# A change to a kernel

A Trainium2 kernel in raw Bass. Each change is traced through the code before it is run; then its result is given, and at the end why.

## The inputs

From the reference program:

~~~python
kernel_name = 'mk_decoder_preln_d1_seqx_r4_b1fb13'
~~~

The reference program's inputs, by name, type and shape:

~~~text
x: float32 [16, 128, 512]
ctx_2048: float32 [16, 128, 512]
mask_BxS2_ik0: int32 [16, 128]
L0_attn_Wqkv: float32 [512, 1536]
L0_attn_bqkv: float32 [1536]
L0_attn_Wo: float32 [512, 512]
L0_attn_bo: float32 [512]
L0_xattn_Wq: float32 [512, 512]
L0_xattn_bq: float32 [512]
L0_xattn_Wk: float32 [512, 512]
L0_xattn_bk: float32 [512]
L0_xattn_Wv: float32 [512, 512]
L0_xattn_bv: float32 [512]
L0_xattn_Wo: float32 [512, 512]
L0_xattn_bo: float32 [512]
L0_xattn_ln_gamma: float32 [512]
L0_xattn_ln_beta: float32 [512]
L0_xattn_residual_scale: float32 []
L0_ffn_gate_weight: float32 [64, 512]
L0_ffn_Wg: float32 [64, 352, 512]
L0_ffn_Wu: float32 [64, 352, 512]
L0_ffn_Wd: float32 [64, 512, 352]
L0_ffn_Sg: float32 [704, 512]
L0_ffn_Su: float32 [704, 512]
L0_ffn_Sd: float32 [512, 704]
~~~

## The kernel

This version passes the check below. Parts that the changes do not touch are left out, as marked.

~~~python
import concourse.bass as bass
from concourse import mybir
import math
from contextlib import ExitStack
F32 = mybir.dt.float32
F32R = mybir.dt.float32r
BF16 = mybir.dt.bfloat16
I32 = mybir.dt.int32
U32 = mybir.dt.uint32
ALU = mybir.AluOpType
ACT = mybir.ActivationFunctionType
AX = mybir.AxisListType.X
P = 128
BATCH, SEQ, H = 16, 128, 512
T = BATCH * SEQ
KC = H // P
NH, HD = 16, 32
HPC = P // HD
SCALE = float(HD) ** -0.5
LN_EPS = 1e-5
LANES = 2
E, TOPK, GROUPS, TOPG = 64, 6, 8, 3
# ... lines 23 to 44 left out
    pieces = []
# ... lines 46 to 55 left out
        self.eng, self.sem, self.n = eng, sem, 0
    def link(self, ins):
        self.n += 1
        ins.then_inc(self.sem, 1)
        self.eng.wait_ge(self.sem, self.n)
XQ = 4
# ... lines 62 to 65 left out
    ex = [[("x", t) for t in range(b, 2 * XQ, 2)] for b in range(2)]
# ... lines 67 to 78 left out
def self_phase(nc, x_in, pieces, bqkv, bo, out_x, stage, ident, ahead):
    with ExitStack() as ctx:
        def sb(name, shape, dt=F32):
            return ctx.enter_context(nc.sbuf_tensor("s_" + name, shape, dt))
# ... lines 83 to 85 left out
        def sem(name):
            sems.append(nc.alloc_semaphore("s_" + name))
            return sems[-1]
        def ring(make, name, n, *a):
            return [make(f"{name}{b}", *a) for b in range(n)]
# ... lines 91 to 95 left out
        bias_v = sb("bias_v", [P, H])
        bias_out = sb("bias_out", [P, H])
        minus_half = sb("minus_half", [P, 1])
# ... lines 99 to 102 left out
        x_sb = ring(sb, "x", 3, [P, H])
        xn = ring(sb, "xn", 2, [P, H])
        stats = ring(sb, "stats", 2, [P, 6])
        mv = ring(sb, "mv", 2, [P, 2])
        rstd = ring(sb, "rstd", 2, [P, 1])
        xT = ring(lambda n, *a: [sb(n + "_hi", *a), sb(n + "_lo", *a)], "xT", 2, [P, KC, W], F32R)
        qkT = ring(sb, "qkT", 2, [P, 2 * KC, W])
        v_sb = ring(sb, "v", 2, [P, H])
# ... lines 111 to 117 left out
        attn = sb("attn", [P, H])
# ... lines 119 to 122 left out
        pj = ring(pb, "pj", 2)
        sc = ring(pb, "sc", HPC)
        ex = ring(pb, "ex", 2)
        s_vec = sem("vec_loaded")
        s_const = sem("const_ready")
        s_ident = sem("ident_ready")
        s_stage = [sem(f"stage_loaded{n}") for n in range(STAGES)]
        s_hi, s_lo = sem("weight_hi"), sem("weight_lo")
# ... lines 131 to 133 left out
        s_rstd = sem("rstd_ready")
        s_xn = sem("xn_ready")
        s_xt = sem("xnT_in_psum")
        s_xh = sem("xT_hi_ready")
        s_pj = sem("projection_in_psum")
        s_pr = ring(sem, "projection_read", 2)
        s_er = ring(sem, "exchange_read", 2)
# ... lines 141 to 148 left out
        s_pv = sem("pv_in_psum")
        s_ah = sem("attnT_hi_ready")
        s_al = sem("attnT_lo_ready")
# ... lines 152 to 158 left out
        def bank_of(use):
            return proj_use[use] % 2
        def filled(use):
            return proj_use[use] + 1
        def emptied(use):
            return proj_use[use] // 2 + 1
        def ex_of(t):
            return t % 2 if t < 2 * XQ else 0
        def exchanged(b, use):
            return ex_use[b][use] + 1
# ... lines 169 to 181 left out
            def load_xr(t):
                if t >= 2:
                    sp.wait_ge(s_xb, t - 1)
                sp.dma_start(xr[t % 2][:], x_in[t * P:(t + 1) * P, :]).then_inc(s_xr[t % 2], 16)
            def store(t):
                sp.wait_ge(s_pr[bank_of(("o", t))], emptied(("o", t)))
                sp.dma_start(out_x[t * P:(t + 1) * P, :], x1[t % 2][:]).then_inc(s_st[t % 2], 16)
# ... lines 189 to 235 left out
            def residual(t):
                pool.wait_ge(s_xr[t % 2], 16 * (t // 2 + 1))
                if t >= 2:
                    pool.wait_ge(s_pr[bank_of(("o", t - 2))], emptied(("o", t - 2)))
                pool.tensor_tensor(xb[t % 2][:], xr[t % 2][:], bias_out[:], ALU.add).then_inc(s_xb, 1)
            def attn_lo(t):
                pool.wait_ge(s_ah, t + 1)
                if t:
                    pool.wait_ge(s_pj, filled(("o", t - 1)))
                pool.tensor_tensor(aT[1][:].rearrange("p c s -> p (c s)"), attn[:],
                                   aT[0][:].rearrange("p c s -> p (c s)").bitcast(F32), ALU.subtract).then_inc(s_al, 1)
# ... lines 247 to 272 left out
            def x_hi(t):
                act.wait_ge(s_xt, t + 1)
                act.activation(xT[t // XQ % 2][0][:, :, t % XQ * P:(t % XQ + 1) * P],
                               ex[ex_of(t)][:].rearrange("p (k s) -> p k s", k=KC), ACT.Copy).then_inc(s_xh, 1)
# ... lines 277 to 283 left out
            def exps(t, j):
                act.wait_ge(s_max, HPC * t + j + 1)
                for c in range(KC):
                    ins = act.activation(prb[:, j, c, :], prb[:, j, c, :], ACT.Exp, bias=nmax[:, j, c:c + 1])
                ins.then_inc(s_exp, 1)
# ... lines 289 to 298 left out
            def attn_hi(t):
                act.wait_ge(s_er[0], exchanged(0, ("pv", t)))
                if t:
                    act.wait_ge(s_pj, filled(("o", t - 1)))
                act.activation(aT[0][:].rearrange("p c s -> p (c s)"), attn[:], ACT.Copy).then_inc(s_ah, 1)
# ... lines 304 to 347 left out
            def norm_stats(t):
                dve.wait_ge(s_x[t % 3], 16 * (t // 3 + 1))
                link(dve.bn_stats(stats[t % 2][:], x_sb[t % 3][:]))
                dve.memset(scratch[:], 0.0)
                dve.bn_aggr(mv[t % 2][:], stats[t % 2][:]).then_inc(s_var, 1)
            def normed(t):
                dve.wait_ge(s_rstd, t + 1)
                if t >= 2:
                    dve.wait_ge(s_xt, t - 1)
                dve.tensor_scalar(xn[t % 2][:], x_sb[t % 3][:], mv[t % 2][:, 0:1], rstd[t % 2][:, 0:1], ALU.subtract,
                                  ALU.mult).then_inc(s_xn, 1)
# ... lines 359 to 443 left out
        def _(pe):
# ... lines 445 to 448 left out
            def exchange(b, use):
                if ex_use[b][use]:
                    pe.wait_ge(s_er[b], ex_use[b][use])
                return ex[b][:]
# ... lines 453 to 527 left out
            for t in range(BATCH):
# ... lines 529 to 547 left out
                if t:
                    if t == 1:
                        pe.wait_ge(s_lo, 4 * KC)
                    project_out(t - 1)
# ... lines 552 to 560 stand in the diff
    if n >= QUADS:
# ... lines 562 to 566 left out
def cross_fresh(t):
    q, r = divmod(t, XQ)
    if q + 1 >= QUADS:
        return []
    return [XQ * (q + 1) + s for s in ((0,), (1, 2), (3,), ())[r]]
def cross_context(t):
    q, r = divmod(t, XQ)
    if q + 2 >= QUADS:
        return []
# ... lines 576 to 589 stand in the diff
    for t in range(BATCH + DRAIN):
        units = cross_units(t)
        proj += units[0:2]
# ... lines 593 to 607 stand in the diff
            ex[1] += [("sum", t)]
    return {u: n for n, u in enumerate(proj)}, [{u: n for n, u in enumerate(e)} for e in ex]
def cross_phase(nc, x_in, ctx_in, pieces, vecs, out_x, stage, loaded_before, route, ident):
    with ExitStack() as ctx:
        def sb(name, shape, dt=F32):
            return ctx.enter_context(nc.sbuf_tensor("c_" + name, shape, dt))
# ... lines 614 to 616 left out
        def sem(name):
            sems.append(nc.alloc_semaphore("c_" + name))
            return sems[-1]
        def ring(make, name, n, *a):
            return [make(f"{name}{b}", *a) for b in range(n)]
        proj_use, ex_use = cross_uses()
        W = XQ * P
        NG = len(CROSS_GROUPS)
        VR, XR = 6, 3
# ... lines 626 to 629 left out
        wo = [sb("wo_hi", [P, KC, H], F32R), sb("wo_lo", [P, KC, H], F32R)]
# ... lines 631 to 637 stand in the diff
        rs = sb("rs", [P, 1])
        eps_rs = sb("eps_rs", [P, 1])
        minus_half = sb("minus_half", [P, 1])
# ... lines 641 to 646 stand in the diff
        pick = sb("pick", [P, KC, HD])
        spread = sb("spread", [P, KC, HPC, HD])
# ... lines 649 to 657 left out
        x_sb = ring(sb, "x", XR, [P, H])
# ... lines 659 to 664 stand in the diff
        qT = sb("qT", [P, KC, W])
        kT = ring(sb, "kT", 2, [P, KC, W])
        v_sb = ring(sb, "v", VR, [P, H])
# ... lines 668 to 670 left out
        attn = sb("attn", [P, H])
        aT = [sb("aT_hi", [P, KC, P], F32R), sb("aT_lo", [P, KC, P], F32R)]
        xb = ring(sb, "xb", 2, [P, H])
        x3 = ring(sb, "x3", 2, [P, H])
        stats2 = sb("dstats", [P, 6])
        mv2 = sb("dmv", [P, 2])
        fac = sb("fac", [P, 1])
# ... lines 678 to 683 stand in the diff
        dlt = stage[:, 5, :]
        lneg = sb("lneg", [P, BATCH])
        lsum = sb("lsum", [P, BATCH])
        prob = ring(sb, "prob", 2, [P, PAIR, E])
# ... lines 688 to 697 left out
        posn = sb("posn", [P, PAIR, E])
        count = sb("count", [P, E])
        posk = sb("posk", [P, PAIR * TOPK])
        over = sb("over", [P, PAIR * TOPK])
# ... lines 702 to 704 left out
        lmax = sb("lmax", [E, PAIR])
# ... lines 706 to 708 left out
        pj = ring(pb, "pj", 2)
        sc = ring(pb, "sc", HPC)
        ex = ring(pb, "ex", 2)
        s_vec, s_mask = sem("vec_loaded"), sem("mask_loaded")
        s_bk, s_bq, s_bv = sem("bias_k_loaded"), sem("bias_q_loaded"), sem("bias_v_loaded")
        s_bqs = sem("bias_q_scaled")
        s_const = sem("const_ready")
        s_stage = [sem(f"stage_loaded{n}") for n in range(STAGES)]
        s_hi, s_lo = sem("weight_hi"), sem("weight_lo")
# ... lines 718 to 721 left out
        s_var, s_rstd, s_xn = sem("var_ready"), sem("rstd_ready"), sem("xn_ready")
        s_xt, s_xh, s_xl = sem("xnT_in_psum"), sem("xT_hi_ready"), sem("xT_lo_ready")
        s_ch, s_cl, s_cd = sem("ctx_hi_ready"), sem("ctx_lo_ready"), sem("ctx_lo_ready_early")
        s_pj = sem("projection_in_psum")
        s_pr = ring(sem, "projection_read", 2)
        s_er = ring(sem, "exchange_read", 2)
        s_sc, s_exp, s_clip = sem("scores_in_psum"), sem("exp_ready"), sem("scores_bounded")
        s_sum, s_rinv, s_rb = sem("sums_in_psum"), sem("rinv_ready"), sem("rinv_in_psum")
        s_pv, s_ah, s_al = sem("pv_in_psum"), sem("attnT_hi_ready"), sem("attnT_lo_ready")
        s_xb = sem("residual_ready")
        s_var2, s_fac, s_x3 = sem("delta_var_ready"), sem("delta_factor_ready"), sem("x3_ready")
        s_var3, s_rstd3, s_xf = sem("x3_var_ready"), sem("x3_rstd_ready"), sem("xf_ready")
# ... lines 734 to 740 stand in the diff
        def split_piece(n):
            t, k, _, m = pieces[n][1]
            hi, lo = (wk, wv, wq, wo, gate)[t]
            return (hi[:, k, :], lo[:, k, :]), m
        def bank_of(use):
            return proj_use[use] % 2
        def filled(use):
            return proj_use[use] + 1
        def emptied(use):
            return proj_use[use] // 2 + 1
        def exchanged(b, use):
            return ex_use[b][use] + 1
# ... lines 753 to 758 left out
        before = STAGES
# ... lines 760 to 762 left out
        def _(sp):
# ... lines 764 to 781 left out
            def load_w(n):
# ... lines 783 to 791 stand in the diff
                load_ctx(m)
            sp.dma_start(bias_k[:], vecs[1].rearrange("(c p) -> p c", p=P),
                         allow_slow_non_contiguous=True).then_inc(s_bk, 16)
            for m in range(XR):
                load_x(m)
            for n in range(before, 2 * KC):
# ... lines 798 to 804 stand in the diff
            for src, dst in zip(vecs[3:], (bias_out, gamma, beta, rs)):
                sp.dma_start(dst[:], src.partition_broadcast(P)).then_inc(s_vec, 16)
# ... lines 807 to 816 left out
            load_x(XQ + 1)
# ... lines 818 to 833 stand in the diff
            sp.dma_start(table[:, CAP - 1:CAP], last_tok[:], allow_slow_non_contiguous=True).then_inc(s_lst, 16)
            sp.wait_ge(s_lst, 16)
            for b in range(2):
                sp.wait_ge(s_st[b], 16 * BATCH // 2)
                sp.wait_ge(s_stf[b], 16 * BATCH // 2)
        @block.gpsimd
        def _(pool):
            chain = Steps(pool, s_pool)
            lk = chain.link
            lk(pool.memset(minus_half[:], -0.5))
            lk(pool.memset(eps[:], LN_EPS))
# ... lines 845 to 851 stand in the diff
                if m >= XQ:
                    pool.wait_ge(s_pj, filled(("v", m - XQ)))
                pool.tensor_tensor(cT[1][:, :, cols], ctx_at(m).rearrange("p (k s) -> p k s", k=KC),
                                   cT[0][:, :, cols].bitcast(F32), ALU.subtract).then_inc(s_cl, 1)
            def residual(t):
                pool.wait_ge(s_xr[t % 2], 16 * (t // 2 + 1))
                pool.tensor_tensor(xb[t % 2][:], xb[t % 2][:], beta[:], ALU.add).then_inc(s_xb, 1)
            def delta_factor(t):
                pool.wait_ge(s_var2, t + 1)
                lk(pool.tensor_tensor(fac[:], mv2[:, 1:2], eps_rs[:], ALU.add))
# ... lines 862 to 869 stand in the diff
                    at = t * TOPK + k
# ... lines 871 to 915 left out
            for m in range(XQ, 2 * XQ):
# ... lines 917 to 938 stand in the diff
            def split_hi(n):
# ... lines 940 to 945 left out
            def context_hi(m):
# ... lines 947 to 950 left out
                act.activation(cT[0][:, :, cols], ctx_at(m).rearrange("p (k s) -> p k s", k=KC),
                               ACT.Copy).then_inc(s_ch, 1)
            def x_hi(m):
                cols = slice(m % XQ * P, (m % XQ + 1) * P)
                act.wait_ge(s_xt, m + 1)
# ... lines 956 to 963 stand in the diff
                if kind == "q" and q:
# ... lines 965 to 967 left out
                dst, b, scale = (qT, bias_q, SCALE) if kind == "q" else (kT[q % 2], bias_k, 1.0)
                act.activation(dst[:, i, :], pj[bank_of(use)][:], ACT.Identity, bias=b[:, i:i + 1],
                               scale=scale).then_inc(s_pr[bank_of(use)], 1)
            def exps(t, j):
                act.wait_ge(s_clip, HPC * t + j + 1)
                act.activation(prT[:, j, :, :], prT[:, j, :, :], ACT.Exp,
                               scale=attend[:, t:t + 1], bias=not_bias[:, t:t + 1]).then_inc(s_exp, 1)
            def rinv_out(t):
                act.wait_ge(s_rb, t + 1)
                if t:
# ... lines 978 to 985 stand in the diff
                act.wait_ge(s_ft, t + 1)
                if t:
                    act.wait_ge(s_lg, t)
                act.activation(fT[0][:], ex[0][:].rearrange("p (k s) -> p k s", k=KC), ACT.Copy).then_inc(s_fh, 1)
            def route_exp(t):
                g = group_of(t)
# ... lines 992 to 999 stand in the diff
                context_hi(m)
            for n in range(KC, 2 * KC):
# ... lines 1002 to 1052 stand in the diff
        @block.vector
        def _(dve):
# ... lines 1055 to 1058 left out
            def split_lo(n):
                (hi, lo), m = split_piece(n)
                dve.wait_ge(s_hi, n + 1)
                dve.tensor_tensor(lo, stage[:, n % STAGES, 0:m], hi.bitcast(F32), ALU.subtract).then_inc(s_lo, 1)
            def context_lo(m):
                cols = slice(m * P, (m + 1) * P)
                dve.wait_ge(s_ch, m + 1)
# ... lines 1066 to 1072 stand in the diff
                dve.wait_ge(s_mask, 16)
                link(dve.tensor_scalar(attend[:], imask[:], 0.5, None, ALU.is_gt))
                dve.tensor_scalar(not_bias[:], attend[:], 1.0, CLIP, ALU.subtract, ALU.mult).then_inc(s_att, 1)
            def delta_eps():
                dve.wait_ge(s_const, 1)
                link(dve.reciprocal(eps_rs[:], rs[:]))
                link(dve.tensor_scalar(eps_rs[:], eps_rs[:], LN_EPS, None, ALU.mult))
            def norm_stats(m):
                dve.wait_ge(s_x[m % XR], 16 * (m // XR + 1))
# ... lines 1082 to 1104 stand in the diff
                    dve.wait_ge(s_pv, t)
                dve.tensor_scalar(prT[:, j, :, :], sc[j][:].rearrange("p (c s) -> p c s", c=KC), -CLIP, CLIP, ALU.max,
                                  ALU.min).then_inc(s_clip, 1)
            def row_sums(t):
# ... lines 1109 to 1111 left out
                dve.reciprocal(rinv[:], ex[1][:, 0:P]).then_inc(s_er[1], 1)
# ... lines 1113 to 1121 stand in the diff
                dve.tensor_tensor(dlt, pj[bank_of(use)][:], bias_out[:], ALU.add).then_inc(s_pr[bank_of(use)], 1)
                dve.wait_ge(s_pr[bank_of(use)], emptied(use))
# ... lines 1124 to 1126 left out
            def delta(t):
# ... lines 1128 to 1132 left out
                dve.scalar_tensor_tensor(x3[t % 2][:], dlt, fac[:, 0:1], xb[t % 2][:], ALU.mult, ALU.add).then_inc(s_x3, 1)
                dve.wait_ge(s_x3, t + 1)
# ... lines 1135 to 1160 stand in the diff
                step_aside()
# ... lines 1162 to 1176 left out
                link(dve.tensor_tensor(grouped, grouped, gmask[:, 0:n, :].rearrange("p t g -> p (t g)").unsqueeze(2)
                                       .broadcast_to([P, n * GROUPS, GSIZE]), ALU.mult))
            def choose_experts(g):
# ... lines 1180 to 1185 stand in the diff
                link(ins)
# ... lines 1187 to 1198 left out
                with nc.allow_low_precision(reason="zeros and a single one are summed"):
# ... lines 1200 to 1202 left out
                    ins.then_inc(s_choice, 1)
            def place_tokens(g):
                a, b = CROSS_GROUPS[g]
                n = b - a
# ... lines 1207 to 1217 stand in the diff
                link(ins)
                link(dve.tensor_reduce(posk[:, m], onehot[:, 0:n * TOPK * E].rearrange("p (a e) -> p a e", e=E), AX, ALU.add))
# ... lines 1220 to 1237 left out
                split_lo(n)
# ... lines 1239 to 1268 stand in the diff
                if 1 <= t <= BATCH:
# ... lines 1270 to 1309 stand in the diff
        @block.tensor
        def _(pe):
# ... lines 1312 to 1315 left out
            def exchange(b, use):
                if ex_use[b][use]:
                    pe.wait_ge(s_er[b], ex_use[b][use])
                return ex[b][:]
# ... lines 1320 to 1343 left out
            def scores(t):
                q, toks = t // XQ, slice(t % XQ * P, (t % XQ + 1) * P)
                if t % XQ == 0:
                    for kind in ("k", "q"):
                        for i in range(KC - 2, KC):
                            use = (kind, q, i)
# ... lines 1350 to 1355 stand in the diff
                        ins = pe.matmul(sc[j][:, c * P:(c + 1) * P], kT[q % 2][r, c, toks], qT[r, c, toks],
# ... lines 1357 to 1375 left out
            def widen(t):
# ... lines 1377 to 1379 left out
                                    start=True, stop=True)
# ... lines 1381 to 1387 stand in the diff
                ins.then_inc(s_pj, 1)
            def turn_final(t):
# ... lines 1390 to 1409 stand in the diff
                    ins = pe.matmul(out[:, (i + 1) * E:(n + 1) * E].rearrange("p (t e) -> p t e", e=E), all_ones[:],
                                    chosen[:, PAIR - n + i, :].unsqueeze(1).broadcast_to([P, n - i, E]), start=False,
                                    stop=i == n - 1)
                ins.then_inc(s_pos, 1)
# ... lines 1414 to 1424 left out
            for t in range(BATCH + DRAIN):
                units = cross_units(t)
                fresh = cross_fresh(t)
                if t < BATCH:
                    scores(t)
                if 1 <= t <= BATCH:
# ... lines 1431 to 1453 stand in the diff
                    sums(t)
# ... lines 1455 to 1467 left out
        def sb(name, shape, dt=F32):
            return ctx.enter_context(nc.sbuf_tensor("e_" + name, shape, dt))
# ... lines 1470 to 1472 left out
        def sem(name):
            sems.append(nc.alloc_semaphore("e_" + name))
            return sems[-1]
# ... lines 1476 to 1544 left out
            def store(g, b):
                e = 2 * g + b
                sp.wait_ge(s_y[0], e + 1)
                sp.wait_ge(s_y[1], e + 1)
                sp.dma_start(y_out[bass.ds(e * CAP, CAP), :].rearrange("(f p) n -> p f n", p=HALF), y_sb[b][:]
                             ).then_inc(s_st[b], 16)
# ... lines 1551 to 1824 left out
        def sb(name, shape, dt=F32):
            return ctx.enter_context(nc.sbuf_tensor("h_" + name, shape, dt))
# ... lines 1827 to 1829 left out
        def sem(name):
            sems.append(nc.alloc_semaphore("h_" + name))
            return sems[-1]
# ... lines 1833 to 1836 left out
        xf_sb = sb("xf", [P, QT, H])
# ... lines 1838 to 1848 left out
        tr, gt, up, dn = two(pb, "tr"), two(pb, "gt"), two(pb, "up"), two(pb, "dn")
        s_wh, s_wl = sem("weight_hi"), sem("weight_lo")
        s_xf = sem("xf_loaded")
# ... lines 1852 to 1864 left out
        pieces = []
# ... lines 1866 to 1883 left out
            def store(q, t):
                b = t % 2
                sp.wait_ge(s_o[b], q * (QT // 2) + t // 2 + 1)
                sp.dma_start(out[bass.ds((q * QT + t) * P, P), :], o_sb[b][:]).then_inc(s_st[b], 16)
# ... lines 1888 to 1931 left out
            def x_hi(q):
                for t in range(QT):
                    act.wait_ge(s_t, QT * q + t + 1)
                    act.activation(xT[0][:, :, t * P:(t + 1) * P], tr[t % 2][:].rearrange("p (k s) -> p k s", k=KC),
                                   ACT.Copy).then_inc(s_th, 1)
# ... lines 1937 to 1963 left out
            def x_lo(q):
                for t in range(QT):
                    cols = slice(t * P, (t + 1) * P)
                    dve.wait_ge(s_th, QT * q + t + 1)
                    dve.tensor_tensor(xT[1][:, :, cols], tr[t % 2][:].rearrange("p (k s) -> p k s", k=KC),
                                      xT[0][:, :, cols].bitcast(F32), ALU.subtract).then_inc(s_tl, 1)
# ... lines 1970 to 2081 left out
        x3 = nc.dram_tensor("x3_dram", [T, H], F32, kind="Internal").ap()
        xf = nc.dram_tensor("xf_dram", [T, H], F32, kind="Internal").ap()
        table = nc.dram_tensor("table_dram", [2 * SLOTS, 1], F32, kind="Internal").ap()
# ... lines 2085 to 2117 left out
~~~

## The check

Each version is built for the chip and then run in the instruction-level simulator with its race detector on. The run must end, and the outputs must be finite and agree with the reference within bounds. A version can fail by a data race, a semaphore race, a deadlock, NaN or inf, wrong values, a read of memory that it has not written, or a refusal by the build. The simulator fills memory that was never written with NaN and refuses most reads of bytes that still belong to an earlier tile.

## Change 1, to the kernel above

~~~diff
--- before.py
+++ after.py
@@ -552,9 +552,9 @@
                 rinv_T(t)
                 attend_v(t)
             project_out(BATCH - 1)
-CROSS_GROUPS = ((0, 2), (2, 4), (4, 6), (6, 8), (8, 10), (10, 12), (12, 14), (14, 15), (15, 16))
+CROSS_GROUPS = ((0, 1), (1, 3), (3, 5), (5, 7), (7, 9), (9, 11), (11, 13), (13, 14), (14, 15), (15, 16))
 PAIR = 2
-DRAIN = 3
+DRAIN = 4
 def cross_units(t):
     q, r = divmod(t, XQ)
     n = q + 1
@@ -576,14 +576,18 @@
     return [XQ * (q + 2) + s for s in ((), (), (0, 1), (2, 3))[r]]
 def group_steps(g):
     last = CROSS_GROUPS[g][1] - 1
-    return last + 2, last + 3
+    return last + 3, last + 4
 def scatters(t, late):
     if t >= BATCH:
-        return {16: [(12, 0, 6), (13, 0, 6)], 17: [(14, 0, 6)], 18: [(15, 0, 6)]}[t] if late else \
-            [(11, 3, 6)] if t == BATCH else []
-    half = 2 * (t - 4) + int(late) - 1
-    tile, part = divmod(half, 2)
-    return [(tile, 3 * part, 3 * part + 3)] if half >= 0 else []
+        return {16: [(11, 0, 3)], 17: [(11, 3, 6), (12, 0, 6), (13, 0, 6)], 18: [(14, 0, 6)],
+                19: [(15, 0, 6)]}[t] if late else [(10, 3, 6)] if t == BATCH else []
+    half = 2 * (t - 5) + int(late)
+    if t == 4 and late:
+        return [(0, 0, 3)]
+    if half < 0:
+        return []
+    tile, part = divmod(half + 1, 2)
+    return [(tile, 3 * part, 3 * part + 3)]
 def cross_uses():
     proj = [("k", 0, i) for i in range(KC)] + [("v", t) for t in range(XQ)] + [("q", 0, i) for i in range(KC)]
     ex = [[], [("x", m) for m in range(XQ)]]
@@ -593,15 +597,9 @@
         ex[1] += [("rb", t - 1)] if 1 <= t <= BATCH else []
         ex[1] += [("x", m) for m in cross_fresh(t)]
         if 2 <= t < BATCH + 2:
-            ex[0] += [("xf", t - 2)]
-        if 1 <= t <= BATCH:
+            ex[0] += [("xf", t - 2), ("lg", t - 2)]
+        if t <= BATCH:
             proj += [("o", t - 1)]
-        if 2 <= t < BATCH + 2:
-            ex[1] += [("lg", t - 2)]
-        for g in range(len(CROSS_GROUPS)):
-            if group_steps(g)[1] == t:
-                ex[0] += [("last", g)]
-                ex[1] += [("pos", g)]
         proj += units[2:3]
         if t < BATCH:
             ex[0] += [("pv", t)]
@@ -631,7 +629,7 @@
         gate = [sb("gate_hi", [P, KC, E], F32R), sb("gate_lo", [P, KC, E], F32R)]
         bias_q = sb("bias_q", [P, KC])
         bias_k = sb("bias_k", [P, KC])
-        bias_v = sb("bias_v", [P, H])
+        bias_v = sb("bias_v", [P, KC])
         bias_out = sb("bias_out", [P, H])
         gamma = sb("gamma", [P, H])
         beta = sb("beta", [P, H])
@@ -641,6 +639,7 @@
         eps = sb("eps", [P, 1])
         mark = sb("mark", [P, 1])
         scratch = sb("scratch", [P, 1])
+        pause = sb("pause", [P, 1])
         imask = sb("imask", [P, BATCH], I32)
         attend = sb("attend", [P, BATCH])
         not_bias = sb("not_bias", [P, BATCH])
@@ -659,6 +658,7 @@
         stats = ring(sb, "stats", XR, [P, 6])
         mv = ring(sb, "mv", XR, [P, 2])
         rstd = ring(sb, "rstd", XR, [P, 1])
+        nmr = ring(sb, "nmr", XR, [P, 1])
         ctx_sb = ring(sb, "ctx", 2, [P, H])
         xT = [sb("xT_hi", [P, KC, W], F32R), sb("xT_lo", [P, KC, W], F32R)]
         cT = [sb("cT_hi", [P, KC, W], F32R), sb("cT_lo", [P, KC, W], F32R)]
@@ -678,6 +678,7 @@
         stats3 = sb("fstats", [P, 6])
         mv3 = sb("fmv", [P, 2])
         rstd3 = sb("rstd3", [P, 1])
+        nmr3 = sb("nmr3", [P, 1])
         fT = [sb("xfT_hi", [P, KC, P], F32R), sb("xfT_lo", [P, KC, P], F32R)]
         onehot = stage[:, 0:2, :].rearrange("p a b -> p (a b)")
         xf = [stage[:, 3, :], stage[:, 4, :]]
@@ -734,7 +735,8 @@
         s_st, s_stf = ring(sem, "x3_stored", 2), ring(sem, "xf_stored", 2)
         s_ft, s_fh, s_fl = sem("xfT_in_psum"), sem("xfT_hi_ready"), sem("xfT_lo_ready")
         s_lg, s_lm = sem("logits_in_psum"), sem("logit_max_ready")
-        s_choice, s_pos = sem("choice_ready"), sem("positions_in_psum")
+        s_choice, s_pos, s_posr = sem("choice_ready"), sem("positions_in_psum"), sem("positions_read")
+        s_bo, s_bvb = sem("bias_out_ready"), sem("bias_v_spread")
         s_ws, s_zero, s_sct = sem("write_slots_ready"), sem("table_cleared"), sem("tokens_scattered")
         s_last, s_lst = sem("last_tokens_ready"), sem("last_tokens_stored")
         s_dve, s_pool = sem("dve_step"), sem("pool_step")
@@ -783,9 +785,10 @@
                 sp.wait_ge(s_lo, n - STAGES + 1)
                 src, (_, _, _, m) = pieces[n]
                 sp.dma_start(stage[:, n % STAGES, 0:m], src).then_inc(s_stage[n % STAGES], 16)
-            def store(t):
+            def store_x3(t):
                 sp.wait_ge(s_x3, t + 1)
                 sp.dma_start(out_x[t * P:(t + 1) * P, :], x3[t % 2][:]).then_inc(s_st[t % 2], 16)
+            def store_xf(t):
                 sp.wait_ge(s_xf, t + 1)
                 sp.dma_start(route["xf"][t * P:(t + 1) * P, :], xf[t % 2]).then_inc(s_stf[t % 2], 16)
             for m in range(CR):
@@ -798,7 +801,8 @@
                 load_w(n)
             sp.dma_start(bias_q[:], vecs[0].rearrange("(c p) -> p c", p=P),
                          allow_slow_non_contiguous=True).then_inc(s_bq, 16)
-            sp.dma_start(bias_v[:], vecs[2].partition_broadcast(P)).then_inc(s_bv, 16)
+            sp.dma_start(bias_v[:], vecs[2].rearrange("(c p) -> p c", p=P),
+                         allow_slow_non_contiguous=True).then_inc(s_bv, 16)
             sp.dma_start(imask[:], route["mask"]).then_inc(s_mask, 16)
             for n in range(2 * KC, 3 * KC):
                 load_w(n)
@@ -818,16 +822,18 @@
             load_x(XQ + 2)
             load_xr(0)
             load_xr(1)
-            for t in range(BATCH + 1):
+            for t in range(BATCH + 2):
+                if t >= 2:
+                    store_x3(t - 2)
+                    if t < BATCH:
+                        load_xr(t)
                 for m in cross_fresh(t):
                     if m + XR < BATCH:
                         load_x(m + XR)
                 for m in cross_context(t):
                     load_ctx(m)
-                if t:
-                    store(t - 1)
-                    if t + 1 < BATCH:
-                        load_xr(t + 1)
+                if t >= 2:
+                    store_xf(t - 2)
             sp.wait_ge(s_last, 1)
             sp.wait_ge(s_sct, 16 * TOPK * BATCH)
             table = route["table"][0:SLOTS, :].rearrange("(e c) o -> e (c o)", c=CAP)
@@ -845,7 +851,9 @@
             def inv_std(m):
                 pool.wait_ge(s_var, m + 1)
                 lk(pool.tensor_tensor(rstd[m % XR][:], mv[m % XR][:, 1:2], eps[:], ALU.add))
-                pool.tensor_tensor(rstd[m % XR][:], rstd[m % XR][:], minus_half[:], ALU.pow).then_inc(s_rstd, 1)
+                lk(pool.tensor_tensor(rstd[m % XR][:], rstd[m % XR][:], minus_half[:], ALU.pow))
+                pool.tensor_scalar(nmr[m % XR][:], mv[m % XR][:, 0:1], rstd[m % XR][:, 0:1], -1.0, ALU.mult,
+                                   ALU.mult).then_inc(s_rstd, 1)
             def context_lo(m):
                 cols = slice(m % XQ * P, (m % XQ + 1) * P)
                 pool.wait_ge(s_ch, m + 1)
@@ -862,8 +870,11 @@
                 pool.tensor_tensor(fac[:], fac[:], minus_half[:], ALU.pow).then_inc(s_fac, 1)
             def final_rstd(t):
                 pool.wait_ge(s_var3, t + 1)
+                if t:
+                    pool.wait_ge(s_xf, t)
                 lk(pool.tensor_tensor(rstd3[:], mv3[:, 1:2], eps[:], ALU.add))
-                pool.tensor_tensor(rstd3[:], rstd3[:], minus_half[:], ALU.pow).then_inc(s_rstd3, 1)
+                lk(pool.tensor_tensor(rstd3[:], rstd3[:], minus_half[:], ALU.pow))
+                pool.tensor_scalar(nmr3[:], mv3[:, 0:1], rstd3[:, 0:1], -1.0, ALU.mult, ALU.mult).then_inc(s_rstd3, 1)
             def scatter(t, k0, k1):
                 pool.wait_ge(s_ws, group_of(t) + 1)
                 for k in range(k0, k1):
@@ -917,22 +928,22 @@
                 context_lo(m)
             inv_std(XQ)
             for t in range(BATCH + DRAIN):
+                if 2 <= t < BATCH + 2:
+                    final_rstd(t - 2)
                 for b, k0, k1 in scatters(t, False):
-                    if t == 4:
-                        pool.wait_ge(s_zero, 16)
                     scatter(b, k0, k1)
+                if 1 <= t <= BATCH:
+                    residual(t - 1)
+                for m in cross_context(t):
+                    context_lo(m)
                 if t < BATCH:
-                    residual(t)
                     for m in cross_fresh(t + 1):
                         inv_std(m)
-                for m in cross_context(t):
-                    context_lo(m)
                 if 1 <= t <= BATCH:
                     delta_factor(t - 1)
-                    final_rstd(t - 1)
+                if t == 4:
+                    pool.wait_ge(s_zero, 16)
                 for b, k0, k1 in scatters(t, True):
-                    if t == 4:
-                        pool.wait_ge(s_zero, 16)
                     scatter(b, k0, k1)
         @block.scalar
         def _(act):
@@ -956,8 +967,25 @@
                 if m >= XQ:
                     act.wait_ge(s_pj, filled(("q", m // XQ - 1, KC - 1)))
                 act.activation(xT[0][:, :, cols], ex[1][:].rearrange("p (k s) -> p k s", k=KC), ACT.Copy).then_inc(s_xh, 1)
+            def normed(m):
+                act.wait_ge(s_rstd, m + 1)
+                act.activation(x_sb[m % XR][:], x_sb[m % XR][:], ACT.Identity, bias=nmr[m % XR][:],
+                               scale=rstd[m % XR][:]).then_inc(s_xn, 1)
+            def final_norm(t):
+                act.wait_ge(s_rstd3, t + 1)
+                if t >= 2:
+                    act.wait_ge(s_stf[t % 2], 16 * (t // 2))
+                    act.wait_ge(s_ft, t - 1)
+                act.activation(xf[t % 2], x3[t % 2][:], ACT.Identity, bias=nmr3[:], scale=rstd3[:]).then_inc(s_xf, 1)
+            def values_out(use):
+                t = use[1]
+                act.wait_ge(s_pj, filled(use))
+                if t >= VR:
+                    act.wait_ge(s_pv, t - VR + 1)
+                act.activation(v_sb[t % VR][:], pj[bank_of(use)][:], ACT.Copy).then_inc(s_pr[bank_of(use)], 1)
             def unit_out(use):
                 if use[0] == "v":
+                    values_out(use)
                     return
                 kind, q, i = use
                 act.wait_ge(s_pj, filled(use))
@@ -978,8 +1006,10 @@
                     act.wait_ge(s_er[0], exchanged(0, ("pv", t - 1)))
                 act.activation(rb[:], ex[1][:], ACT.Copy).then_inc(s_er[1], 1)
             def attn_hi(t):
-                act.wait_ge(s_er[0], exchanged(0, ("pv", t)))
-                if t:
+                if t < 0:
+                    act.wait_ge(s_bvb, 1)
+                else:
+                    act.wait_ge(s_er[0], exchanged(0, ("pv", t)))
                     act.wait_ge(s_pj, filled(("o", t - 1)))
                 act.activation(aT[0][:].rearrange("p c s -> p (c s)"), attn[:], ACT.Copy).then_inc(s_ah, 1)
             def final_hi(t):
@@ -992,8 +1022,8 @@
                 act.wait_ge(s_lm, t + 1)
                 if g >= 2:
                     act.wait_ge(s_choice, g - 1)
-                act.activation(prob[g % 2][:, t - CROSS_GROUPS[g][0], :], ex[1][:, 0:E], ACT.Exp, bias=lneg[:, t:t + 1],
-                               accum_out=lsum[:, t:t + 1]).then_inc(s_er[1], 1)
+                act.activation(prob[g % 2][:, t - CROSS_GROUPS[g][0], :], ex[0][:, 0:E], ACT.Exp, bias=lneg[:, t:t + 1],
+                               accum_out=lsum[:, t:t + 1]).then_inc(s_er[0], 1)
             for n in range(KC):
                 split_hi(n)
             for m in range(CR):
@@ -1002,51 +1032,62 @@
                 split_hi(n)
             act.wait_ge(s_bk, 16)
             for i in range(KC):
+                if i < XR:
+                    normed(i)
                 unit_out(("k", 0, i))
             for n in range(2 * KC, 3 * KC):
                 split_hi(n)
             for m in range(XQ):
+                unit_out(("v", m))
+                if m == XR:
+                    normed(m)
                 x_hi(m)
                 context_hi(XQ + m)
             act.wait_ge(s_bqs, 1)
             for i in range(KC):
                 unit_out(("q", 0, i))
                 split_hi(3 * KC + i)
+            attn_hi(-1)
             for n in range(4 * KC, len(pieces)):
                 split_hi(n)
+            normed(XQ)
             act.wait_ge(s_att, 1)
             for t in range(BATCH + DRAIN):
                 units = cross_units(t)
+                fresh = cross_fresh(t)
                 late = [u for u in (cross_units(t - 1)[2:3] if t else []) if u[0] == "q" and u[2] == 0]
+                if 1 <= t <= BATCH:
+                    rinv_out(t - 1)
                 if t < BATCH:
                     exps(t, 0)
-                if 1 <= t <= BATCH:
-                    rinv_out(t - 1)
+                    exps(t, 1)
                 for u in late:
                     unit_out(u)
-                if t < BATCH:
-                    exps(t, 1)
                 if 1 <= t <= BATCH:
                     attn_hi(t - 1)
                 if t < BATCH:
                     exps(t, 2)
+                if 2 <= t < BATCH + 2:
+                    final_norm(t - 2)
                 for u in units[0:1]:
                     unit_out(u)
+                for m in fresh[0:1]:
+                    x_hi(m)
                 if t < BATCH:
                     exps(t, 3)
-                fresh = cross_fresh(t)
-                for m in fresh[0:1]:
-                    x_hi(m)
                 for u in units[1:2]:
                     unit_out(u)
-                for m in fresh[1:2]:
-                    x_hi(m)
                 if 2 <= t < BATCH + 2:
                     final_hi(t - 2)
                 for m in cross_context(t):
                     context_hi(m)
+                for m in fresh[1:2]:
+                    x_hi(m)
                 if 2 <= t < BATCH + 2:
                     route_exp(t - 2)
+                if t < BATCH:
+                    for m in cross_fresh(t + 1):
+                        normed(m)
                 for u in units[2:3]:
                     if not (u[0] == "q" and u[2] == 0):
                         unit_out(u)
@@ -1066,7 +1107,7 @@
                 dve.tensor_tensor(cT[1][:, :, cols], ctx_at(m).rearrange("p (k s) -> p k s", k=KC),
                                   cT[0][:, :, cols].bitcast(F32), ALU.subtract).then_inc(s_cd, 1)
             def attn_lo(t):
-                dve.wait_ge(s_ah, t + 1)
+                dve.wait_ge(s_ah, t + 2)
                 dve.tensor_tensor(aT[1][:].rearrange("p c s -> p (c s)"), attn[:],
                                   aT[0][:].rearrange("p c s -> p (c s)").bitcast(F32), ALU.subtract).then_inc(s_al, 1)
             def small_constants():
@@ -1082,23 +1123,11 @@
                 link(dve.bn_stats(stats[m % XR][:], x_sb[m % XR][:]))
                 step_aside()
                 dve.bn_aggr(mv[m % XR][:], stats[m % XR][:]).then_inc(s_var, 1)
-            def normed(m):
-                dve.wait_ge(s_rstd, m + 1)
-                dve.tensor_scalar(x_sb[m % XR][:], x_sb[m % XR][:], mv[m % XR][:, 0:1], rstd[m % XR][:, 0:1], ALU.subtract,
-                                  ALU.mult).then_inc(s_xn, 1)
             def x_lo(m):
                 cols = slice(m % XQ * P, (m % XQ + 1) * P)
                 dve.wait_ge(s_xh, m + 1)
                 dve.tensor_tensor(xT[1][:, :, cols], ex[1][:].rearrange("p (k s) -> p k s", k=KC),
                                   xT[0][:, :, cols].bitcast(F32), ALU.subtract).then_inc(s_er[1], 1)
-            def unit_out(use):
-                if use[0] != "v":
-                    return
-                t = use[1]
-                dve.wait_ge(s_pj, filled(use))
-                if t >= VR:
-                    dve.wait_ge(s_pv, t - VR + 1)
-                dve.tensor_tensor(v_sb[t % VR][:], pj[bank_of(use)][:], bias_v[:], ALU.add).then_inc(s_pr[bank_of(use)], 1)
             def bounded(t, j):
                 dve.wait_ge(s_sc, t + 1)
                 if t:
@@ -1113,9 +1142,14 @@
             def attn_out(t):
                 dve.wait_ge(s_pv, t + 1)
                 dve.wait_ge(s_er[1], exchanged(1, ("rb", t)))
-                if t:
-                    dve.wait_ge(s_al, t)
+                dve.wait_ge(s_al, t + 1)
                 dve.tensor_tensor(attn[:], ex[0][:], rb[:], ALU.mult).then_inc(s_er[0], 1)
+            def values_bias():
+                use = ("o", -1)
+                dve.wait_ge(s_const, 1)
+                dve.wait_ge(s_pj, filled(use))
+                dve.tensor_tensor(bias_out[:], pj[bank_of(use)][:], bias_out[:], ALU.add).then_inc(s_pr[bank_of(use)], 1)
+                dve.wait_ge(s_pr[bank_of(use)], emptied(use))
             def output(t):
                 use = ("o", t)
                 dve.wait_ge(s_pj, filled(use))
@@ -1135,26 +1169,19 @@
                 link(dve.bn_stats(stats3[:], x3[t % 2][:]))
                 step_aside()
                 dve.bn_aggr(mv3[:], stats3[:]).then_inc(s_var3, 1)
-            def final_norm(t):
-                dve.wait_ge(s_rstd3, t + 1)
-                if t >= 2:
-                    dve.wait_ge(s_stf[t % 2], 16 * (t // 2))
-                    dve.wait_ge(s_ft, t - 1)
-                dve.tensor_scalar(xf[t % 2], x3[t % 2][:], mv3[:, 0:1], rstd3[:, 0:1], ALU.subtract,
-                                  ALU.mult).then_inc(s_xf, 1)
             def final_lo(t):
                 dve.wait_ge(s_fh, t + 1)
                 dve.tensor_tensor(fT[1][:], ex[0][:].rearrange("p (k s) -> p k s", k=KC), fT[0][:].bitcast(F32),
                                   ALU.subtract).then_inc(s_er[0], 1)
             def route_max(t):
                 dve.wait_ge(s_lg, t + 1)
-                dve.tensor_reduce(lneg[:, t:t + 1], ex[1][:, 0:E], AX, ALU.max, negate=True).then_inc(s_lm, 1)
+                dve.tensor_reduce(lneg[:, t:t + 1], ex[0][:, 0:E], AX, ALU.max, negate=True).then_inc(s_lm, 1)
             def rank_experts(g):
                 a, b = CROSS_GROUPS[g]
                 n = b - a
                 pr = prob[g % 2][:, 0:n, :]
                 grouped = pr.rearrange("p t (g n) -> p (t g) n", g=GROUPS)
-                dve.wait_ge(s_er[1], exchanged(1, ("lg", b - 1)))
+                dve.wait_ge(s_er[0], exchanged(0, ("lg", b - 1)))
                 link(dve.reciprocal(lsum[:, a:b], lsum[:, a:b]))
                 link(dve.tensor_tensor(pr, pr, lsum[:, a:b].unsqueeze(2).broadcast_to([P, n, E]), ALU.mult))
                 link(dve.tensor_reduce(gmax[:, 0:n, :].rearrange("p t g -> p (t g)"), grouped, AX, ALU.max))
@@ -1180,6 +1207,7 @@
                 a, b = CROSS_GROUPS[g]
                 n = b - a
                 pr = prob[g % 2]
+                link(dve.memset(pause[:], 0.0))
                 step_aside()
                 for i in range(n):
                     ins = dve.max(top[:, i, :], pr[:, i, :])
@@ -1207,11 +1235,10 @@
                 cols = slice(a * TOPK, b * TOPK)
                 m = slice(0, n * TOPK)
                 dve.wait_ge(s_pos, g + 1)
-                dve.tensor_reduce(lmax[:, 0:n], ex[0][0:E, 0:n * P].rearrange("p (t s) -> p t s", s=P), AX,
-                                  ALU.max).then_inc(s_er[0], 1)
-                link(dve.tensor_tensor(posn[:, 0:n, :], ex[1][:, 0:n * E].rearrange("p (t e) -> p t e", e=E),
+                dve.tensor_reduce(lmax[:, 0:n], sc[1][0:E, 0:n * P].rearrange("p (t s) -> p t s", s=P), AX, ALU.max)
+                link(dve.tensor_tensor(posn[:, 0:n, :], sc[0][:, 0:n * E].rearrange("p (t e) -> p t e", e=E),
                                        count[:].unsqueeze(1).broadcast_to([P, n, E]), ALU.add))
-                dve.tensor_tensor(count[:], ex[1][:, n * E:(n + 1) * E], count[:], ALU.add).then_inc(s_er[1], 1)
+                dve.tensor_tensor(count[:], sc[0][:, n * E:(n + 1) * E], count[:], ALU.add).then_inc(s_posr, 1)
                 for i in range(n):
                     one = onehot[:, i * TOPK * E:(i + 1) * TOPK * E].rearrange("p (k e) -> p k e", k=TOPK)
                     ins = dve.tensor_tensor(one, one, posn[:, i, :].unsqueeze(1).broadcast_to([P, TOPK, E]), ALU.mult)
@@ -1239,30 +1266,31 @@
             norm_stats(0)
             norm_stats(1)
             norm_stats(2)
-            normed(0)
-            normed(1)
             small_constants()
             for n in range(2 * KC, 3 * KC):
                 split_lo(n)
-            normed(2)
-            norm_stats(3)
+            x_lo(0)
+            x_lo(1)
+            norm_stats(XR)
+            x_lo(2)
+            x_lo(3)
             dve.wait_ge(s_bv, 16)
-            for t in range(XQ):
-                unit_out(("v", t))
-                x_lo(t)
-                if t == 0:
-                    normed(3)
+            dve.tensor_copy(attn[:].rearrange("p (c s) -> p c s", c=KC),
+                            bias_v[:].unsqueeze(2).broadcast_to([P, KC, P])).then_inc(s_bvb, 1)
             for n in range(3 * KC, 4 * KC):
                 split_lo(n)
+            norm_stats(XQ)
+            dve.wait_ge(s_bvb, 1)
+            attn_lo(-1)
             for n in range(4 * KC, len(pieces)):
                 split_lo(n)
-            norm_stats(XQ)
-            normed(XQ)
             delta_eps()
             for t in range(BATCH + DRAIN):
-                units = cross_units(t)
                 fresh = cross_fresh(t)
-                ahead = cross_fresh(t + 1)
+                choosing = [g for g in range(NG) if group_steps(g)[0] == t]
+                placing = [g for g in range(NG) if group_steps(g)[1] == t]
+                if 2 <= t < BATCH + 2:
+                    delta(t - 2)
                 if t < BATCH:
                     bounded(t, 0)
                     bounded(t, 1)
@@ -1270,40 +1298,30 @@
                     attn_out(t - 1)
                 if t < BATCH:
                     bounded(t, 2)
-                    bounded(t, 3)
                 if 1 <= t <= BATCH:
                     attn_lo(t - 1)
-                if 2 <= t < BATCH + 2:
-                    final_norm(t - 2)
-                for u in units[0:1]:
-                    unit_out(u)
-                for m in ahead:
-                    norm_stats(m)
+                if t < BATCH:
+                    bounded(t, 3)
+                for g in placing:
+                    place_tokens(g)
                 for m in fresh[0:1]:
                     x_lo(m)
-                for u in units[1:2]:
-                    unit_out(u)
+                for g in choosing:
+                    rank_experts(g)
+                if 2 <= t < BATCH + 2:
+                    final_lo(t - 2)
+                for m in cross_fresh(t + 1):
+                    norm_stats(m)
+                if t == 0:
+                    values_bias()
+                elif t <= BATCH:
+                    output(t - 1)
                 for m in fresh[1:2]:
                     x_lo(m)
                 if 2 <= t < BATCH + 2:
-                    final_lo(t - 2)
-                for m in ahead:
-                    normed(m)
-                if 1 <= t <= BATCH:
-                    output(t - 1)
-                if 2 <= t < BATCH + 2:
                     route_max(t - 2)
-                for g in range(NG):
-                    if group_steps(g)[1] == t:
-                        place_tokens(g)
-                for g in range(NG):
-                    if group_steps(g)[0] == t:
-                        rank_experts(g)
-                        choose_experts(g)
-                if 1 <= t <= BATCH:
-                    delta(t - 1)
-                for u in units[2:3]:
-                    unit_out(u)
+                for g in choosing:
+                    choose_experts(g)
                 if t < BATCH:
                     row_sums(t)
             dve.tensor_copy(last_tok[:], last_tok[:]).then_inc(s_last, 1)
@@ -1350,6 +1368,9 @@
                             pe.wait_ge(s_pr[bank_of(use)], emptied(use))
                 if t:
                     pe.wait_ge(s_clip, HPC * t)
+                placed = [g for g in range(NG) if group_steps(g)[1] < t]
+                if placed:
+                    pe.wait_ge(s_posr, len(placed))
                 for c in range(KC):
                     for j in range(HPC):
                         r = slice(j * HD, (j + 1) * HD)
@@ -1381,7 +1402,7 @@
                 ins.then_inc(s_rb, 1)
             def project_out(t):
                 out = fill(("o", t))
-                pe.wait_ge(s_al, t + 1)
+                pe.wait_ge(s_al, t + 2)
                 for k in range(KC):
                     ins = matmul3(pe, out, (aT[0][:, k, :], aT[1][:, k, :]), (wo[0][:, k, :], wo[1][:, k, :]),
                                   k == 0, k == KC - 1)
@@ -1390,20 +1411,25 @@
                 pe.wait_ge(s_xf, t + 1)
                 transpose4(pe, exchange(0, ("xf", t)), xf[t % 2], ident[:]).then_inc(s_ft, 1)
             def logits(t):
-                out = exchange(1, ("lg", t))[:, 0:E]
+                out = exchange(0, ("lg", t))[:, 0:E]
                 pe.wait_ge(s_er[0], exchanged(0, ("xf", t)))
                 for k in range(KC):
                     ins = matmul3(pe, out, (fT[0][:, k, :], fT[1][:, k, :]), (gate[0][:, k, :], gate[1][:, k, :]),
                                   k == 0, k == KC - 1)
                 ins.then_inc(s_lg, 1)
-            def positions(g):
+            def positions(t, g):
                 a, b = CROSS_GROUPS[g]
                 n = b - a
                 pe.wait_ge(s_choice, g + 1)
-                out = exchange(0, ("last", g))
+                if t < BATCH:
+                    for j in range(2):
+                        pe.wait_ge(s_clip, HPC * t + j + 1)
+                elif g:
+                    pe.wait_ge(s_posr, g)
+                out = sc[1][:]
                 for i in range(n):
                     pe.matmul(out[0:E, i * P:(i + 1) * P], chosen[:, PAIR - n + i, :], diag_pos[:], start=True, stop=True)
-                out = exchange(1, ("pos", g))
+                out = sc[0][:]
                 pe.matmul(out[:, 0:(n + 1) * E], before_me[:], chosen[:, PAIR - n:PAIR + 1, :].rearrange("p t e -> p (t e)"),
                           start=True, stop=False)
                 for i in range(n):
@@ -1431,23 +1457,25 @@
                     widen(t - 1)
                 for u in units[0:1]:
                     unit(u)
+                for g in range(NG):
+                    if group_steps(g)[1] == t:
+                        positions(t, g)
                 for m in fresh[0:1]:
                     turn_x(m)
                 for u in units[1:2]:
                     unit(u)
+                if 2 <= t < BATCH + 2:
+                    turn_final(t - 2)
+                if t <= BATCH:
+                    if t == 0:
+                        pe.wait_ge(s_lo, 4 * KC)
+                    if t == 2:
+                        pe.wait_ge(s_lo, len(pieces))
+                    project_out(t - 1)
                 for m in fresh[1:2]:
                     turn_x(m)
                 if 2 <= t < BATCH + 2:
-                    turn_final(t - 2)
-                if 1 <= t <= BATCH:
-                    if t == 1:
-                        pe.wait_ge(s_lo, len(pieces))
-                    project_out(t - 1)
-                if 2 <= t < BATCH + 2:
                     logits(t - 2)
-                for g in range(NG):
-                    if group_steps(g)[1] == t:
-                        positions(g)
                 for u in units[2:3]:
                     unit(u)
                 if t < BATCH:
~~~

### Trace

1. Hunks in order.
   - `CROSS_GROUPS` becomes ten groups, `DRAIN` becomes 4, `group_steps` shifts to last+3 and last+4, and `scatters` is rewritten.
   - `cross_uses`: `lg` moves to `ex[0]`, `last` and `pos` leave the exchange banks, and `("o", -1)` is added.
   - Buffers: `bias_v` shrinks to [P, KC]; `pause`, `nmr`, `nmr3` are new. Semaphores `s_posr`, `s_bo`, `s_bvb` are new.
   - SP: `store` is split in two and both parts move to step t for tile t-2.
   - Pool: `nmr` and `nmr3` are computed, the loop is reordered, and `final_rstd` waits on `s_xf`.
   - ACT: takes `normed`, `final_norm` and `values_out`; `attn_hi(-1)` is added.
   - DVE: `values_bias` is added and the step is reordered; `place_tokens` reads `sc[0]` and `sc[1]`.
   - PE: `project_out(-1)`, `positions(t, g)` in the score banks, and a wait on `s_posr` in `scores`.

2. Groups. Last tiles are 0, 2, 4, 6, 8, 10, 12, 13, 14, 15. Choosing falls on steps 3, 5, ..., 15, 16, 17, 18 and placing on 4, 6, ..., 16, 17, 18, 19. `BATCH + DRAIN` = 20 covers step 19. In a shared step DVE places g before it chooses g+1, and `place_tokens` waits `s_pos` g+1, so `chosen` has been read before it is rewritten.

3. Can `positions` overwrite live scores? At t=4 it waits `s_clip` 4*4+2 = 18, so `bounded(4,0)` and `bounded(4,1)` have read `sc[0]` and `sc[1]`. `scores(5)` has `placed` = [0] and waits `s_posr` 1. The reduce of `sc[1]` has no increment, but the third DVE instruction carries it; the Trainium skill page on PSUM calls the VectorE queue strict FIFO. At t=17 the wait is `s_posr` 7, given by `place_tokens(6)` in step 16. At t=16, `choose_experts(6)` ran in DVE step 15 behind the last clips, and `s_choice` 7 carries that. Ordered.

4. Exchange bank 0. The list per step is xf, lg, pv. PE issues `turn_final`, `logits`, then the pv work. The increments are `final_lo`, `route_exp`, `attn_out`, one each. `route_max` reads before `s_lm` releases `route_exp`. The counts match. Bank 1 holds rb, x, sum, one increment each.

5. The bias fold. DVE fills `attn` with `bias_v` per partition and chunk, `attn_hi(-1)` makes `s_ah` 1, and `attn_lo(-1)` waits -1+2 = 1 and makes `s_al` 1. `project_out(-1)` waits `s_al` 1 and `s_lo` 16, which covers `wo` as pieces 12 to 15. `attn_out(0)` waits `s_al` 1 before overwriting `attn`. Each normalised row sums to one, so the bias contributes `bias_v @ wo` to each token. `gate` is covered by the wait at t == 2, ahead of `logits(0)`. No disagreement here.

6. `final_norm` on ACT. Does `delta(t+2)` overwrite `x3` too early? Pool step t+3 runs `final_rstd(t+1)`, which waits `s_xf` t+1, ahead of `delta_factor(t+2)`. The printed lines do not show `delta`'s own waits (1128 to 1132 are left out), yet `fac` can reach it only through `s_fac`. `nmr3` is guarded by the same `s_xf` wait. `nmr` is guarded through the x reload that follows the transpose.

7. Prologue. ACT runs `unit_out(("v", 3))`, then `normed(3)`, then `x_hi(3)`. PE's order there is left out, so no cycle is shown. DVE `norm_stats(XR)` follows `x_lo(1)`, after x[0] was transposed.

8. `scatters`, run by hand. `half = 2*(t-5)+int(late)`, then `divmod(half + 1, 2)`.
   - t=4 late: (0,0,3). t=5 early: half 0, (0,3,6). t=5 late: half 1, (1,0,3).
   - t=10 early: half 10, divmod(11,2) = (5,1), giving (5,3,6). Late: (6,0,3).
   - t=14 early: half 18, (9,3,6). Late: (10,0,3).
   - t=15 early: half 20, divmod(21,2) = (10,1), giving (10,3,6). Late: half 21, (11,0,3).
   - t=16 early: `[(10, 3, 6)]`. Late: `[(11, 0, 3)]`.
   - t=17 late: (11,3,6), (12,0,6), (13,0,6). t=18: (14,0,6). t=19: (15,0,6).
   The old text gave half = 21 at t=15 early and 22 late, then (11,3,6) at t=16. The new formula gives the same tiles per step as the old one, while the tail table starts one step behind it. Tiles (10,3,6) and (11,0,3) are therefore scattered twice.

9. Count. Steps 4 late to 15 late hold 23 halves, 69 scatters. Step 16 adds 6, step 17 adds 3+12, step 18 adds 6, step 19 adds 6: total 102. SP has `sp.wait_ge(s_sct, 16 * TOPK * BATCH)` = 1536, which is 96 scatters. The increment line of `scatter` is left out, but the passing version issues exactly 96 and waits for 96*16, so each gives 16. The new total is 1632.

10. Consequence. The wait at 1536 may be met with six scatters still outstanding, and which 96 meet it is not fixed. The Trainium skill's DMA page states that DMAs are not ordered across the 16 engines and that only a full completion count proves landing. SP may then write `table[:, CAP - 1:CAP]` beside outstanding increments of `s_sct`. The duplicates also write the same table rows with no printed wait between them, a possible data race.

11. Does the early scatter hang Pool first? At t=5 late Pool needs `s_ws` 2, from DVE step 6. DVE `delta(4)` needs factor and residual from Pool step 5, issued ahead of the scatter. ACT may stall at `final_norm(4)` in step 6, after `exps(6,2)`. PE reaches `positions(6,1)` after scores, widen and one unit, whose bank was freed in step 5. DVE places group 1 and frees Pool. No cycle in the printed lines.

12. Weighing. The banks, bias fold and moved norms close. The surplus of 96 on `s_sct` is present on every schedule, so the wait is met by an undetermined set of increments. A semaphore race is the likeliest report, with a data race on the repeated rows or the last table column next. Equal values written twice leave a small chance of passing.

Verdict before the run: it fails with a semaphore race (chance of passing: 12 in 100).

### Result

The version failed with a data race.

~~~text
RaceCondition: Single-core race (core 0)
WRITE(table_dram) without proper synchronization with prior op WRITE(table_dram) that updates c_tokens_scattered to 1024, but this WRITE only waited on c_tokens_scattered >= 0. Both are SDMA packets (numbered per (queue, engine) ring, over the whole run, in the order their producers registered them): prior is packet #64 on SWDGE queue 0 (qPoolDynamic) engine 0; current is packet #70 on SWDGE queue 0 (qPoolDynamic) engine 0: same ring (engine 0), but no packet from #64 up to (not including) #70 carries DMB or WB, and a bit on the later packet itself orders nothing before it. Remedy: DMB or WB o [cut]
Prior Instruction I-4779 :  PL DMACopy out=[dt.float32@table_dram_set:[[1, 24576], [1, 1]]] in=[dt.float32@c_token_set+10:[[16, 128], [1, 1]], dt.uint32@c_wslot_set+63:[[96, 128], [1, 1]], R[Pool_last_index_4777]] queue=qPoolDynamic mode=Copy oob_is_err=True cce_op=AluOpType.bypass single_packet=False ant_dge_precooked=False  update:S[c_tokens_scattered]+=16
Current Instruction I-4812 :  PL DMACopy out=[dt.float32@table_dram_set:[[1, 24576], [1, 1]]] in=[dt.float32@c_token_set+10:[[16, 128], [1, 1]], dt.uint32@c_wslot_set+63:[[96, 128], [1, 1]], R[Pool_last_index_4810]] queue=qPoolDynamic mode=Copy oob_is_err=True cce_op=AluOpType.bypass single_packet=False ant_dge_precooked=False  update:S[c_tokens_scattered]+=16
~~~

## Trying a fix

Steps 8 and 10 found it. I-4779 and I-4812 both send tile 10, k = 3 (`c_token_set+10`, `c_wslot_set+63`): the former's `c_tokens_scattered` 1024 is scatter 64, while the latter waited for 0. `divmod(half + 1, 2)` must stop at (10, 0, 3) before step 16.

~~~diff
--- before.py
+++ after.py
@@ -582,10 +582,10 @@
         return {16: [(11, 0, 3)], 17: [(11, 3, 6), (12, 0, 6), (13, 0, 6)], 18: [(14, 0, 6)],
                 19: [(15, 0, 6)]}[t] if late else [(10, 3, 6)] if t == BATCH else []
-    half = 2 * (t - 5) + int(late)
+    half = 2 * (t - 5) + int(late) - 1
     if t == 4 and late:
         return [(0, 0, 3)]
-    if half < 0:
+    if half < 1:
         return []
-    tile, part = divmod(half + 1, 2)
+    tile, part = divmod(half, 2)
     return [(tile, 3 * part, 3 * part + 3)]
 def cross_uses():
~~~

Step 4 late sends half 0, and steps 6 early to 15 late send halves 1 to 20: 63 scatters. The tail adds 33, so 96 distinct ones meet the wait at 1536. Each group is now scattered no earlier than its placing step, so Pool no longer waits a step ahead. The remaining risk is a fault in the drain steps that the early stop hid. Chance of passing: 88 in 100.

The patched version passed the check.

The run confirms that 96 scatters, each sent once, remove the race and that the drain steps hide no second fault in the simulator; the patched version was not run on a chip. It is a cure. Step 5 now scatters nothing and halves 1 to 20 go out one step later, which gives up that early issue. Moving the tail table instead, to begin with (11, 3, 6), was not run.

## Why change 1 failed

The deciding rule comes from the message: two writes of the same place on one ring, with no barrier and no wait between them, are unordered. The Trainium skill's DMA page agrees. Before the change the formula ended with (11, 0, 3) at t=15 late and the table took up at (11, 3, 6), so no row was sent twice.

On a chip the reported pair rewrites equal tokens to equal slots, so it alone should be harmless. However, 102 scatters reach 1632 against SP's wait for 1536, so some of them may still be in flight when SP goes on. Whether a later reader meets that is not run.

The trace in hindsight. Steps 8 and 9 found the cause. The false step is 12, which ranked "A semaphore race is the likeliest report" above the repeated rows. Step 10 had already written that the duplicates reach the same rows "with no printed wait between them", but called it only possible. The ranking would need the surplus at SP's wait to be met before the double write. The printed loops show the reverse: the second (10, 3, 6) is issued in Pool step 16, while `sp.wait_ge(s_sct, 16 * TOPK * BATCH)` can be satisfied only after 96 scatters, which end with step 18. The order of events does not remove the pair either, since `s_sct` appears in no printed Pool wait. Step 12's "small chance" from equal values was wrong too, because the message's rule looks at ordering and not at values.

To carry over. When a schedule is a formula for early steps and a table for the tail, list the items on both sides of the seam and count the total against the final wait. If a DMA write is issued twice with no completion wait, explicit drain or barrier between, expect the write pair to be reported before any surplus at a later wait.
